# A change to a kernel

A Trainium2 kernel in raw Bass. Each change is traced through the code before it is run; then its result is given, and at the end why.

## The inputs

From the reference program:

~~~python
kernel_name = 'mk_perceiver_d1_seqx_r8_b17c1d'
~~~

The reference program's inputs, by name, type and shape:

~~~text
x: float32 [2, 128, 128]
ctx_1024: float32 [2, 2048, 128]
L0_xattn_Wq: float32 [128, 128]
L0_xattn_bq: float32 [128]
L0_xattn_Wk: float32 [128, 128]
L0_xattn_bk: float32 [128]
L0_xattn_Wv: float32 [128, 128]
L0_xattn_bv: float32 [128]
L0_xattn_Wo: float32 [128, 128]
L0_xattn_bo: float32 [128]
L0_attn_qkv_w: float32 [384, 128]
L0_attn_proj_w: float32 [128, 128]
L0_attn_proj_b: float32 [128]
L0_attn_slopes: float32 [16]
L0_ffn_keys: float32 [16, 128]
L0_ffn_w1: float32 [16, 512, 128]
L0_ffn_b1: float32 [16, 512]
L0_ffn_w2: float32 [16, 128, 512]
L0_ffn_b2: float32 [16, 128]
L0_ffn_rw: float32 [16, 128]
L0_ffn_rb: float32 [16]
~~~

## The kernel

This version passes the check below. Parts that the changes do not touch are left out, as marked.

~~~python
import numpy as np
import concourse.bass as bass
from concourse import mybir
from contextlib import ExitStack
B, S, D, H = 2, 128, 128, 16
DK = D // H
CTX = 2048
E, F, TOP = 16, 512, 4
FC = F // 128
NK = CTX // 128
PAIRS = H // 2
GH = 4
NG = H // GH
HALF = 64
M_ROWS = 3
TERM0 = 3
POS = [(0, 0), (2, 0), (0, 1), (1, 0), (0, 2), (1, 1)]
N_POS = len(POS)
PICKS = [(0, 0), (0, 2), (1, 1)]
ON_CHIP = 2
Q_ROUNDS = [(0, 1), (2, 3, 6, 7), (4, 5)]
SCALE = DK ** -0.5
LN_EPS = 1e-5
CLIP = 1e-12
MAX_BIAS = 8.0
MINUS_ONES2 = 0xBF80BF80 - (1 << 32)
def build(nc, x, ctxT, wq, wk, wv, wo, bias, bo, qkvw, projw, projb, slopes,
          keysT, w1, b1, w2, b2, rwT, rb, ident_in, blocks_in, rot_in, dist_in, tri_in, quart_in, sumrow_in, pick_in, out):
    fp32, bf16, i32 = mybir.dt.float32, mybir.dt.bfloat16, mybir.dt.int32
    ALU, ACT, AX = mybir.AluOpType, mybir.ActivationFunctionType, mybir.AxisListType
    with ExitStack() as es:
        def sb(name, shape, dt=fp32):
            return es.enter_context(nc.sbuf_tensor(name, shape, dt))
        def sem(name):
            return es.enter_context(nc.semaphore(name))
        ident = sb("ident", [128, 128])
        identb = sb("identb", [128, 128], bf16)
        blocks = sb("blocks", [128, H])
        blocksb = sb("blocksb", [128, H], bf16)
# ... lines 40 to 59 left out
        kr = sb("kr", [128, 2, 1024])
        kmx = sb("kmx", [128, B * H])
        vau = sb("vau", [128, B * NK, H, DK + 1])
        qst = sb("qst", [128, PAIRS, B * S], bf16)
        qf = sb("qf", [128, B * S])
        qr = sb("qr", [128, B * S])
        qp = sb("qp", [128, 3, B * S], bf16)
        NE = 4
        ex = sb("ex", [128, NE, 512])
        mx2 = sb("mx2", [128, B, H, 4])
        mx = sb("mx", [128, B, H])
        mxr = sb("mxr", [128, GH])
        mpad = sb("mpad", [128, 2, GH // 2, 128], bf16)
        oS = sb("oS", [128, B, 512])
        oS2 = sb("oS2", [128, 512])
        x2 = sb("x2", [128, B, D])
        v2s = sb("v2s", [128, B, H, DK + 1])
        zero = sb("zero", [128, 8])
        expo = sb("expo", [128, 64])
        st = sb("st", [128, B, 6])
        mv = sb("mv", [128, B, 2])
        rstd = sb("rstd", [128, B])
        xn = sb("xn", [128, B, D])
        xT = sb("xT", [128, B * S])
        rec = sb("rec", [128, B, H])
        cn = sb("cn", [128, B, D])
        cnT = sb("cnT", [128, B * S])
        qsq = sb("qsq", [128, B * S])
        blbk = sb("blbk", [128, H])
        kmaxc = sb("kmaxc", [B * H, 1])
        count = sb("count", [128, 1])
        fk = sb("fk", [128, 2, 128], bf16)
        fq = sb("fq", [128, 2, 2, 128], bf16)
        fv = sb("fv", [128, GH, DK + 1])
        fo = sb("fo", [128, 128])
        facc = sb("facc", [128, 128])
        sm = sb("sm", [128, B, H])
# ... lines 97 to 109 left out
        wT = sb("wT", [E, B * S])
        nrm = sb("nrm", [128, B, H])
        qbk = sb("qbk", [128, B, H])
        sumq = sb("sumq", [128, B, H])
        low = sb("low", [128, B, H])
        onec = sb("onec", [128, 128])
        flag = sb("flag", [1, 1], i32)
        parts_d = nc.dram_tensor("parts_d", [B, 3, 128, CTX], bf16).ap()
# ... lines 118 to 129 left out
        ps = es.enter_context(nc.psum_tensor("ps", [128, 8, 512], fp32))
# ... lines 131 to 135 left out
        d_wt, d_w2 = ([sem(f"d_{n}{lane}") for lane in range(2)] for n in ("w1p", "w2p"))
        d_fg, d_fc, d_fs = ([sem(f"d_{n}{b}") for b in range(B)] for n in ("fg", "fc", "fs"))
        f_C, f_Cc, f_sc, f_ex, f_max, f_pv, f_add, f_end, f_clr = ([sem(f"s_f_{n}{b}") for b in range(B)] for n in (
            "C", "Cc", "sc", "ex", "max", "pv", "add", "end", "clr"))
        s = {n: sem("s_" + n) for n in (
            "dve", "pool", "init", "rstd", "xn", "xT", "xTc", "q", "q0", "qparts", "kproj", "k0", "kr", "kparts", "kpick",
            "kset", "mxd", "qpick", "qset", "kf", "kparts1", "onesD", "onesA", "bl", "qsq",
            "ksq", "ksq1", "kn", "kmx", "v", "unitA", "redA", "mpad", "mT", "mrow", "scB", "exp", "pv", "kmxT",
            "ones", "v2", "va", "nrm", "lowa", "okc", "tab", "qkv", "rope", "qkT", "qkTc", "s2", "sc2",
            "ex2", "pT", "pTd", "pv2", "lgt", "rex", "rexd", "wts", "pb", "wTp", "wTc", "up", "gelu", "acc", "down", "b2", "b2a",
            "oS", "oT", "bnd", "cnt", "flag", "cn", "cnT", "cnTc", "o")}
        block = es.enter_context(nc.Block())
        N_CONST = 16
        LEAD = 4
        N_W, N_W1 = 8, 6
        N_WARM = 5
        N_HID = 8
        N_EARLY = 10
        SMALL_AT = {34: "sums", 36: "heads", 39: "proj", 41: "normed", 43: "qkv", 45: "qkT"}
        SELF_EXP_AT = {53: [0], 54: [1], 55: [2], 57: [3]}
        def ring_jobs():
            out = []
            for u in range(8 * B * NG):
                out.append(("unit", u))
            return out + [("pair", 0), ("pair", 1)]
        JOBS = ring_jobs()
        SLOT = {job: i % 2 for i, job in enumerate(JOBS)}
        BEFORE = {job: JOBS[i - 2] for i, job in enumerate(JOBS) if i >= 2}
        N_UNITS = 8 * B * NG
        TILES = B * NG * NK // 2
        def weight_jobs():
            out = [("turn", 0)]
            for t in range(TILES):
                out += [("exp", 2 * t), ("exp", 2 * t + 1)]
                if t % 8 == 6 and t + 2 < TILES:
                    out.append(("turn", t // 8 + 1))
                if t in SMALL_AT:
                    out.append((SMALL_AT[t], 0))
            return out
        def down_jobs():
            out = []
            for j in range(2 * B * E):
                out.append(("down", j))
                if j % E == 1:
                    out.append(("wT", j // E))
                if j % E == 2:
                    out.append(("b2", j // E))
            return out
        DJOBS = down_jobs()
        PAIR = [2 * SLOT["pair", i] for i in range(2)]
        SELF = 2 * [PAIR[0], PAIR[0] + 1, PAIR[1], PAIR[1] + 1, 4, 5, 6, 7]
        TAIL = 2 * [PAIR[1], 7]
        LOGITS = 2 * [PAIR[1] + 1, 6]
        DBANK = {job: PAIR[1] + i % 2 for i, job in enumerate(DJOBS)}
        DBEFORE = {job: DJOBS[i - 2] for i, job in enumerate(DJOBS) if i >= 2}
        V_BANK = [2, 3, 2, 3, 5, 6, 4, 5]
        K_BANK = [0, 1, 0, 1, 4, 5, 6, 4]
        EJOBS = weight_jobs()
        EBANK = {job: 4 + (i + 2) % 3 for i, job in enumerate(EJOBS)}
        EBEFORE = {job: EJOBS[i - 3] for i, job in enumerate(EJOBS) if i >= 3}
        def unit_of(u):
            g = u // 8
            return g // NG, 2 * (g % NG) + (u % 8) // 4, u % 4
# ... lines 199 to 201 left out
        SUMS_B, HEADS_B, QKV_B, QK_B, NORMS_B = 4, 7, 6, 4, 5
        CLIP_SC, CLIP_PV, CLIP_C = 5, 6, 7
        def bad_rows(eng):
            eng.wait_ge(s["flag"], 1)
            return eng.value_load(flag[0:1, 0:1], min_val=0, max_val=128)
# ... lines 207 to 224 left out
        def _(sp):
# ... lines 226 to 234 left out
            def parts_out(n):
                b, k0 = n // 2, 1024 * (n % 2)
                sp.wait_ge(s["kparts1"] if b else s["kparts"], 2 * (n % 2) + 2)
                sp.dma_start(parts_d[b, :, :, k0:k0 + 1024].rearrange("t r n -> r t n"), kp[:, n]).then_inc(d_kd[n], 16)
            def stack(b, p):
                rows = parts_d[b].rearrange("t (g pp a d) n -> t g pp a d n", g=4, pp=2, a=2)[:, p % 4, p // 4]
                for i, (t0, t1) in enumerate(PICKS):
                    for a in range(2):
                        r0 = HALF * a + TERM0 + i
                        if t0 == t1:
                            src = rows[t0, a].unsqueeze(1).broadcast_to([DK, 2, CTX])
                        else:
                            src = rows[t0:t1 + 1:t1 - t0, a].rearrange("t d n -> d t n")
                        sp.dma_start(kst[r0:r0 + 3 * 15 + 1:3, b, p, :], src).then_inc(d_kp[b][p], 16)
            parts_out(0)
            parts_out(1)
# ... lines 251 to 274 left out
            def up_weights(n):
                if n >= 2:
                    sp.wait_ge(d_wt[n % 2], 16 * (n // 2))
                sp.dma_start(w1s[:, n * E * F // N_W:(n + 1) * E * F // N_W], w1[:, n * E * F // N_W:(n + 1) * E * F // N_W])\
                    .then_inc(d_wt[n % 2], 16)
# ... lines 280 to 312 left out
        def _(pool):
            chain = [0]
            def link(ins):
                chain[0] += 1
                ins.then_inc(s["pool"], 1)
                pool.wait_ge(s["pool"], chain[0])
            def rstds(n, b0=0, b1=B):
                pool.wait_ge(s["rstd"], 2 * n + 1)
                pool.tensor_tensor(rstd[:, b0:b1], rstd[:, b0:b1], expo[:, b0:b1], ALU.pow).then_inc(s["rstd"], 1)
            pool.dma_start(blocks[:], blocks_in).then_inc(d_bl, 16)
            def ones(p0, p1):
                pool.memset(kst[:, 1, p0:p1, :].bitcast(i32), MINUS_ONES2).then_inc(s["ones"], 1)
            def max_terms(g):
                b, hs = g // NG, slice(GH * (g % NG), GH * (g % NG) + GH)
                pool.wait_ge(s["mxd"], g + 1)
                if g >= 2:
                    pool.wait_ge(s["mT"], g - 1)
                m = mpad[:, g % 2].rearrange("p r (a c) -> p (r a) c", a=2)
                link(pool.tensor_copy(m[:, :, 0], mx[:, b, hs]))
                link(pool.tensor_tensor(mxr[:], mx[:, b, hs], m[:, :, 0], ALU.subtract))
                link(pool.tensor_copy(m[:, :, 1], mxr[:]))
                pool.tensor_tensor(m[:, :, 2], mxr[:], m[:, :, 1], ALU.subtract).then_inc(s["mpad"], 1)
            def k_parts(n):
                b, c = n // NG, n % NG
                k3 = [kp[:, n // 2, t, 512 * (n % 2):512 * (n % 2) + 512] for t in range(3)]
                rest = kf[:, c]
                pool.wait_ge(s["kf"], c + 1)
                link(pool.tensor_copy(k3[0], rest))
                link(pool.tensor_tensor(rest, rest, k3[0], ALU.subtract))
                link(pool.tensor_copy(k3[1], rest))
                pool.tensor_tensor(k3[2], rest, k3[1], ALU.subtract).then_inc(s["kparts1"], 1)
            link(pool.memset(expo[:, 0:B], -0.5))
            pool.memset(expo[:, 4:5].bitcast(i32), MINUS_ONES2)
            pool.memset(expo[:, 8:8 + E], float(np.float32(np.e)))
            link(pool.memset(expo[:, 32:64], 0.5))
            pool.memset(vau[:, :, :, DK:DK + 1], 1.0)
            pool.memset(v2s[:, :, :, DK:DK + 1], 1.0)
            rstds(0)
            pool.memset(onec[:], 1.0)
            pool.memset(fq[:].rearrange("p r a n -> p (r a n)").bitcast(i32), 0)
            link(pool.memset(mpad[:].bitcast(i32), 0))
            pool.sem_inc(s["init"], 1)
            pool.wait_ge(d_id, 16)
            pool.tensor_copy(identb[:], ident[:]).then_inc(s["init"], 1)
            pool.wait_ge(d_bl, 16)
            pool.tensor_copy(blocksb[:], blocks[:])
            pool.wait_ge(d_cols, 16)
            pool.tensor_scalar(blbk[:], blocks[:], cols[:, 1:2], None, ALU.mult)
            pool.wait_ge(s["qparts"], 1)
            link(pool.tensor_tensor(qf[:], qr[:], qp[:, 0, :], ALU.add))
            pool.tensor_tensor(qsq[:], qf[:], qf[:], ALU.mult).then_inc(s["qsq"], 1)
            pool.wait_ge(s["kparts"], NG)
            ones(0, 3)
# ... lines 366 to 369 left out
            for c in range(NG):
                k2 = [kp[:, c // 2, t, 512 * (c % 2):512 * (c % 2) + 512] for t in range(2)]
                link(pool.tensor_scalar(tmp, k2[0], cols[:, 1:2], None, ALU.subtract))
                link(pool.tensor_tensor(tmp, tmp, k2[1], ALU.add))
                pool.tensor_tensor(ksq[0][:, c, :], tmp, tmp, ALU.mult).then_inc(s["ksq"], 1)
                pool.wait_ge(s["ksq"], c + 1)
                if c == 0:
# ... lines 377 to 387 left out
            pool.wait_ge(d_const, 16 * N_CONST)
            link(pool.tensor_scalar(sl8[:], slB[:], MAX_BIAS, None, ALU.mult))
            link(pool.tensor_tensor(alibi[:], dist[:].unsqueeze(1).broadcast_to([128, H, 128]),
                                    sl8[:].unsqueeze(2).broadcast_to([128, H, 128]), ALU.mult))
            max_terms(4)
            link(pool.memset(neg[:], -1.0))
            link(pool.tensor_scalar(gk[:], keys_s[:], 2.0, None, ALU.mult))
            link(pool.tensor_tensor(gk[:], gk[:], rw_s[:], ALU.add))
            link(pool.tensor_tensor(ksq2[:], keys_s[:], keys_s[:], ALU.mult))
            link(pool.tensor_tensor(xs[:], xs[:], boB[:].unsqueeze(1).broadcast_to([128, B, D]), ALU.add))
            pool.sem_inc(s["tab"], 1)
            max_terms(5)
            def bias_in(b):
                pool.wait_ge(s["xn"], 2 * b + 2)
                pool.tensor_tensor(xs[:, b, :], xs[:, b, :], pbB[:], ALU.add).then_inc(s["pb"], 1)
            def route_exp(b):
                pool.wait_ge(s["rex"], b + 1)
                pool.tensor_tensor(wr[:, b, :], expo[:, 8:8 + E], wr[:, b, :], ALU.pow).then_inc(s["rexd"], 1)
            rstds(1, 0, 1)
            max_terms(6)
            bias_in(0)
            max_terms(7)
            rstds(2, 0, 1)
            route_exp(0)
            rstds(3, 1, 2)
            bias_in(1)
            rstds(4, 1, 2)
            route_exp(1)
            pool.wait_ge(s["nrm"], 1)
            n32 = nrm[:].rearrange("p b h -> p (b h)")
            pool.tensor_tensor(n32, n32, expo[:, 32:64], ALU.pow).then_inc(s["nrm"], 1)
        @block.vector
        def _(dve):
            chain = [0]
            def link(ins):
                chain[0] += 1
                ins.then_inc(s["dve"], 1)
                dve.wait_ge(s["dve"], chain[0])
            def variances(bs):
                for b in bs:
                    last = dve.bn_stats(st[:, b, :], xs[:, b, :])
                link(last)
                for b in bs:
                    last = dve.bn_aggr(mv[:, b, :], st[:, b, :])
                link(last)
                b0, b1 = bs[0], bs[-1] + 1
                dve.tensor_scalar(rstd[:, b0:b1], mv[:, b0:b1, 1], LN_EPS, None, ALU.add).then_inc(s["rstd"], 1)
            def normed(n, bs):
                dve.wait_ge(s["rstd"], 2 * n + 2)
                if n > 2 * B:
                    link(dve.reciprocal(rstd[:, bs[0]:bs[-1] + 1], rstd[:, bs[0]:bs[-1] + 1]))
                for b in bs:
                    last = dve.tensor_scalar(xn[:, b, :], xs[:, b, :], mv[:, b, 0:1], rstd[:, b:b + 1],
                                             ALU.subtract, ALU.mult)
                last.then_inc(s["xn"], 1)
            def normed_turned(n, bs, src):
                dve.wait_ge(s["xT"], n + 1)
                dve.tensor_copy(xT[:, bs[0] * S:(bs[-1] + 1) * S], src).then_inc(s["xTc"], 1)
            def layer_norm(n):
                bs = range(B)
                variances(bs)
                normed(n, bs)
                normed_turned(n, bs, ps[:, 7, 0:B * S])
            dve.memset(kst[:, 0, ON_CHIP:4, :].bitcast(i32), MINUS_ONES2).then_inc(s["onesD"], 1)
            dve.wait_ge(d_x, 16)
            layer_norm(0)
            def k_parts(n):
                k3 = [kp[:, n // 2, t, 512 * (n % 2):512 * (n % 2) + 512] for t in range(3)]
                dve.wait_ge(s["k0"], n + 1)
                dve.scalar_tensor_tensor(out=kf[:, n], in0=ps[:, K_BANK[n], :], scalar=cols[:, 1:2], in1=k3[0],
                                         op0=ALU.add, op1=ALU.subtract).then_inc(s["kr"], 1)
                dve.wait_ge(s["kr"], n + 1)
                link(dve.tensor_copy(k3[1], kf[:, n]))
                dve.tensor_tensor(k3[2], kf[:, n], k3[1], ALU.subtract).then_inc(s["kparts"], 1)
            def q_parts():
                dve.wait_ge(s["q0"], 1)
                link(dve.scalar_tensor_tensor(out=qr[:], in0=ps[:, 7, B * S:2 * B * S], scalar=cols[:, 0:1], in1=qp[:, 0, :],
                                              op0=ALU.add, op1=ALU.subtract))
                link(dve.tensor_copy(qp[:, 1, :], qr[:]))
                dve.tensor_tensor(qp[:, 2, :], qr[:], qp[:, 1, :], ALU.subtract).then_inc(s["qparts"], 1)
            def norms_max(bank):
                dve.wait_ge(s["kn"], 1)
                dve.tensor_reduce(out=kmx[:].rearrange("p (b h) -> p b h", b=B), in_=ps[:, bank, :].rearrange("p (b c h) -> p b h c", b=B, h=H),
                                  axis=AX.X, op=ALU.max).then_inc(s["kmx"], 1)
            def norms_over_all(bank):
                dve.wait_ge(s["kmxT"], 1)
                dve.tensor_reduce(out=kmaxc[:], in_=ps[0:B * H, bank, 0:128], axis=AX.X, op=ALU.max).then_inc(s["bnd"], 1)
            def bound_terms(bank):
                dve.wait_ge(s["bnd"], 2)
                bnd = [ps[:, bank, B * H * t:B * H * (t + 1)].rearrange("p (b h) -> p b h", b=B) for t in range(3)]
                link(dve.tensor_copy(low[:], bnd[0]))
                link(dve.tensor_copy(qbk[:], bnd[2]))
                dve.scalar_tensor_tensor(out=nrm[:], in0=low[:], scalar=1.02, in1=bnd[1], op0=ALU.mult, op1=ALU.mult).then_inc(s["nrm"], 1)
            def maxima(u):
                b, pair, f = unit_of(u)
                bank = 2 * SLOT["unit", u]
                dve.wait_ge(s["unitA"], u + 1)
                dve.tensor_reduce(out=mx2[:, b, 2 * pair:2 * pair + 2, f], in_=ps[:, bank:bank + 2, :],
                                  axis=AX.X, op=ALU.max).then_inc(s["redA"], 1)
                if u % 8 == 7:
                    g = u // 8
                    hs = slice(GH * (g % NG), GH * (g % NG) + GH)
                    dve.wait_ge(s["redA"], u + 1)
                    dve.tensor_reduce(out=mx[:, b, hs], in_=mx2[:, b, hs, :], axis=AX.X, op=ALU.max).then_inc(s["mxd"], 1)
                if u == 7:
                    dve.wait_ge(s["mxd"], 1)
                    dve.wait_ge(s["init"], 1)
                    m = mpad[:, 0].rearrange("p r (a c) -> p (r a) c", a=2)
                    link(dve.tensor_copy(m[:, :, 0], mx[:, b, hs]))
                    link(dve.tensor_tensor(mxr[:], mx[:, b, hs], m[:, :, 0], ALU.subtract))
                    link(dve.tensor_copy(m[:, :, 1], mxr[:]))
                    dve.tensor_tensor(m[:, :, 2], mxr[:], m[:, :, 1], ALU.subtract).then_inc(s["mpad"], 1)
            def normalise(b, bank):
                r = b % B
                o = ps[:, bank, :].rearrange("p (n g c) -> p n g c", n=NG, g=GH)
                r4 = rec[:, r, :].rearrange("p (n g) -> p n g", n=NG)
                link(dve.reciprocal(r4, o[:, :, :, DK]))
                dve.tensor_tensor(cn[:, r, :].rearrange("p (n g d) -> p n g d", n=NG, g=GH), o[:, :, :, 0:DK],
                                  r4.unsqueeze(3).broadcast_to([128, NG, GH, DK]), ALU.mult).then_inc(s["cn"], 1)
            def sums_in(b, bank):
                dve.wait_ge(s["oT"], 2 * b + 1)
                link(dve.tensor_copy(sumq[:, b, :].rearrange("p (n g) -> p n g", n=NG),
                                     ps[:, bank, :].rearrange("p (n g c) -> p n g c", n=NG, g=GH)[:, :, :, DK]))
            def lowest():
                dve.wait_ge(s["nrm"], 2)
                dve.wait_ge(s["mxd"], 2 * NG)
                link(dve.tensor_tensor(low[:], qbk[:], nrm[:], ALU.subtract))
                dve.tensor_tensor(low[:], low[:], mx[:], ALU.subtract).then_inc(s["lowa"], 1)
            def check():
                dve.wait_ge(s["okc"], 1)
                link(dve.scalar_tensor_tensor(out=qbk[:], in0=sumq[:], scalar=1.01 * CLIP, in1=nrm[:],
                                              op0=ALU.mult, op1=ALU.is_le))
                dve.tensor_reduce(out=count[:], in_=qbk[:].rearrange("p b h -> p (b h)"), axis=AX.X, op=ALU.min).then_inc(s["cnt"], 1)
            def flagged(bank):
                dve.wait_ge(s["cnt"], 2)
                dve.tensor_scalar(flag[:], ps[0:1, bank, 0:1], -1.0, 128.0, ALU.mult, ALU.add).then_inc(s["flag"], 1)
            def clip_sums(b):
                dve.memset(facc[:], 0.0).then_inc(f_clr[b], 1)
                with dve.Fori(0, NG) as n:
                    dve.wait_ge(f_C[b], n + 1)
                    dve.tensor_scalar(fC, ps[:, CLIP_C, :], CLIP, None, ALU.mult).then_inc(f_Cc[b], 1)
                    with dve.Fori(0, NK) as c:
                        it = n * NK + c
                        dve.wait_ge(f_Cc[b], n + 1)
                        dve.wait_ge(f_clr[b], n + 1)
                        dve.wait_ge(f_ex[b], it + 1)
# ... lines 534 to 543 left out
            def heads_turned(b, bank):
                r = b % B
                dve.wait_ge(s["cnT"], 2 * b + 1)
                dve.tensor_scalar(cnT[:, r * S:(r + 1) * S], ps[:, bank, 0:128], cols[:, 2:3], None, ALU.add).then_inc(s["cnTc"], 1)
            def project_in(b, stage, src):
                dve.wait_ge(s["o"], 2 * b + stage + 1)
                if stage:
                    dve.wait_ge(s["pb"], b + 1)
                r = b % B
                link(dve.tensor_tensor(xs[:, r, :], xs[:, r, :], src, ALU.add))
                variances([r])
            def rotate(b, bank):
                dve.wait_ge(s["qkv"], b + 1)
                qk = ps[:, bank, 0:2 * D].rearrange("p (h a d) -> p h a d", h=2 * H, a=2)
                t, u = (rope[b][:, n].rearrange("p (h a d) -> p h a d", h=2 * H, a=2) for n in range(2))
# ... lines 559 to 566 left out
            def qk_turned(b, bank):
                dve.wait_ge(s["qkT"], b + 1)
                dve.tensor_copy(qT[:, b % B, :], ps[:, bank, 0:128])
                dve.tensor_tensor(kq[:, b % B], ps[:, bank, 128:256].unsqueeze(1).broadcast_to([128, GH, 128]),
                                  quart[:].unsqueeze(2).broadcast_to([128, GH, 128]), ALU.mult).then_inc(s["qkTc"], 1)
            def self_unit(u):
                b, hs = u // NG, slice(GH * (u % NG), GH * (u % NG) + GH)
                dve.wait_ge(s["s2"], u + 1)
                link(dve.scalar_tensor_tensor(out=sc[b][:, hs, :].rearrange("p h k -> p (h k)"), in0=ps[:, SELF[u], :], scalar=SCALE,
                                              in1=alibi[:, hs, :].rearrange("p h k -> p (h k)"), op0=ALU.mult, op1=ALU.add))
                link(dve.tensor_reduce(out=sm[:, b % B, hs], in_=sc[b][:, hs, :], axis=AX.X, op=ALU.max))
                if b % B == 0:
                    dve.tensor_tensor(sc[b][:, hs, :], sc[b][:, hs, :], sm[:, 0, hs].unsqueeze(2).broadcast_to([128, GH, 128]),
                                      ALU.subtract).then_inc(s["sc2"], 1)
                else:
                    dve.tensor_scalar(sm[:, 1, hs], sm[:, 1, hs], -1.0, None, ALU.mult).then_inc(s["sc2"], 1)
            def weights_back(u):
                dve.wait_ge(s["pT"], u + 1)
                dve.tensor_copy(pT[u // NG][:, 4 * (u % NG):4 * (u % NG) + 4, :],
                                ps[:, SELF[u], :].rearrange("p (h k) -> p h k", h=4)).then_inc(s["pTd"], 1)
            def heads_turned2(b):
                dve.wait_ge(s["cnT"], 2 * b + 2)
                r = b % B
                dve.tensor_copy(cnT[:, r * S:(r + 1) * S], ps[:, TAIL[b], 0:128]).then_inc(s["cnTc"], 1)
            def normalise2(b):
                dve.wait_ge(s["oT"], 2 * b + 2)
                normalise(b, SELF[NG * b + 1])
            def sums2(b):
                dve.wait_ge(s["pv2"], b + 1)
                dve.tensor_copy(oS2[:], ps[:, SELF[NG * b], :]).then_inc(s["oS"], 1)
# ... lines 597 to 601 left out
            def small(kind, bank):
                if kind == "sums":
                    sums_in(0, bank)
                    normalise(0, bank)
                if kind == "heads":
                    heads_turned(0, bank)
                if kind == "proj":
                    dve.wait_ge(s["tab"], 1)
                    project_in(0, 0, ps[:, bank, 0:128])
                if kind == "normed":
                    normed_turned(1, [0], ps[:, bank, 0:128])
                if kind == "qkv":
                    rotate(0, bank)
                if kind == "qkT":
                    qk_turned(0, bank)
            for u in range(N_UNITS):
                t = u - 8 - LEAD
                if t in SMALL_AT:
                    small(SMALL_AT[t], EBANK[SMALL_AT[t], 0])
                maxima(u)
                if u == 52:
                    normed(1, [0])
            gt, eq = rankw
            def logits_in(b):
                r = b % B
                link(dve.tensor_tensor(x2[:, b % B], xn[:, b % B], xn[:, b % B], ALU.mult))
                link(dve.tensor_reduce(out=x2s[:, r:r + 1], in_=x2[:, b % B], axis=AX.X, op=ALU.add))
                dve.wait_ge(s["lgt"], b + 1)
                link(dve.tensor_scalar(lg[:, b % B], ps[:, LOGITS[b], 0:E], x2s[:, r:r + 1], None, ALU.subtract))
                link(dve.tensor_reduce(out=lmx[:, r:r + 1], in_=lg[:, b % B], axis=AX.X, op=ALU.max))
                dve.tensor_scalar(wr[:, b % B], lg[:, b % B], lmx[:, r:r + 1], None, ALU.subtract).then_inc(s["rex"], 1)
            def ranks(b):
                f_ = lg[:, b % B].unsqueeze(1).broadcast_to([128, E, E])
                e_ = lg[:, b % B].unsqueeze(2).broadcast_to([128, E, E])
                dve.tensor_tensor(gt[:, b % B], f_, e_, ALU.is_gt)
                link(dve.tensor_tensor(eq[:, b % B], f_, e_, ALU.is_equal))
                link(dve.tensor_tensor(eq[:, b % B], eq[:, b % B], tri[:], ALU.mult))
                link(dve.tensor_tensor(gt[:, b % B], gt[:, b % B], eq[:, b % B], ALU.add))
                link(dve.tensor_reduce(out=rk[:, b % B], in_=gt[:, b % B], axis=AX.X, op=ALU.add))
            def route(b):
                r = b % B
                dve.wait_ge(s["rexd"], b + 1)
                link(dve.scalar_tensor_tensor(out=wr[:, b % B], in0=rk[:, b % B], scalar=TOP - 0.5, in1=wr[:, b % B], op0=ALU.is_lt, op1=ALU.mult))
                link(dve.tensor_reduce(out=wsum[:, r:r + 1], in_=wr[:, b % B], axis=AX.X, op=ALU.add))
                link(dve.reciprocal(wsum[:, r:r + 1], wsum[:, r:r + 1]))
                dve.tensor_scalar(wr[:, b % B], wr[:, b % B], wsum[:, r:r + 1], None, ALU.mult).then_inc(s["wts"], 1)
            def weighted(j):
                b, e = j // E, j % E
# ... lines 650 to 655 left out
                dve.scalar_tensor_tensor(out=xs[:, r, :], in0=ps[:, DBANK["down", j], 0:D], scalar=wr[:, r, e:e + 1],
                                         in1=xs[:, r, :], op0=ALU.mult, op1=ALU.add).then_inc(s["acc"], 1)
                if e == 1:
                    dve.wait_ge(s["wTp"], b + 1)
# ... lines 660 to 771 left out
        def _(act):
# ... lines 773 to 785 left out
            def k_first(u):
                act.wait_ge(s["kproj"], u + 1)
                act.activation(kp[:, u // 2, 0, 512 * (u % 2):512 * (u % 2) + 512], ps[:, K_BANK[u], :], ACT.Identity,
                               bias=cols[:, 1:2]).then_inc(s["k0"], 1)
            def k_plain(u):
                act.wait_ge(s["kproj"], u + 1)
                act.wait_ge(s["kparts"], u - NG + 1)
                act.activation(kf[:, u - NG], ps[:, K_BANK[u], :], ACT.Identity, bias=cols[:, 1:2]).then_inc(s["kf"], 1)
                act.activation(ksq[1][:, u - NG, :], ps[:, K_BANK[u], :], ACT.Square).then_inc(s["ksq1"], 1)
            def q_first():
                act.wait_ge(s["q"], 1)
                act.activation(qp[:, 0, :], ps[:, 7, B * S:2 * B * S], ACT.Identity, bias=cols[:, 0:1]).then_inc(s["q0"], 1)
            def k_set(c):
                act.wait_ge(s["kpick"], c + 1)
                act.activation(kst[:, 0, 0:ON_CHIP, 512 * c:512 * c + 512], ps[:, 4:6, :], ACT.Identity, bias=cols[:, 3:4]).then_inc(s["kset"], 1)
            def q_set(i):
                act.wait_ge(s["qpick"], i + 1)
                if i == 1:
                    act.activation(qst[:].rearrange("p (h g) n -> p h g n", g=4)[:, :, 2:4, :],
                                   ps[:, 6:8, :].rearrange("p g (h n) -> p h g n", h=2), ACT.Copy).then_inc(s["qset"], 1)
                else:
                    act.activation(qst[:, 2 * i:2 * i + 2, :], ps[:, 6:8, 0:B * S], ACT.Copy).then_inc(s["qset"], 1)
            def v_piece(n, bank):
                act.wait_ge(s["v"], n + 1)
                act.activation(vau[:, 4 * n:4 * n + 4, :, 0:DK], ps[:, bank, :].rearrange("p (c h d) -> p c h d", c=4, h=H),
                               ACT.Copy).then_inc(s["va"], 1)
            k_first(0)
            k_first(1)
            q_first()
            k_set(0)
            k_first(2)
            q_set(0)
            k_first(3)
            v_piece(0, V_BANK[0])
            k_set(1)
            v_piece(1, V_BANK[1])
            k_set(2)
            v_piece(2, V_BANK[2])
            k_set(3)
            v_piece(3, V_BANK[3])
            q_set(1)
            q_set(2)
            for n in range(NG):
                k_plain(NG + n)
            for n in range(NG, 2 * NG):
                v_piece(n, V_BANK[n])
            def least():
                act.wait_ge(s["lowa"], 1)
                act.activation(nrm[:], low[:], ACT.Exp, scale=SCALE).then_inc(s["okc"], 1)
            def clip_exps(b):
                with act.Fori(0, NG * NK) as it:
                    act.wait_ge(f_sc[b], it + 1)
                    act.activation(fe, ps[:, CLIP_SC, :], ACT.Exp, scale=SCALE).then_inc(f_ex[b], 1)
            def self_exp(u):
                act.wait_ge(s["sc2"], u + 1)
                b, hs = u // NG, slice(GH * (u % NG), GH * (u % NG) + GH)
                if b % B == 0:
                    act.activation(sc[b][:, hs, :], sc[b][:, hs, :], ACT.Exp).then_inc(s["ex2"], 1)
                else:
                    for h in range(GH * (u % NG), GH * (u % NG) + GH):
                        last = act.activation(sc[b][:, h, :], sc[b][:, h, :], ACT.Exp, bias=sm[:, 1, h:h + 1])
                    last.then_inc(s["ex2"], 1)
            def rows(g):
                b, r = g // NG, 2 * (g % NG)
                bank = EBANK["turn", g]
                act.wait_ge(s["mT"], g + 1)
                for a in range(2):
                    last = act.activation(
                        qst[HALF * a:HALF * a + M_ROWS, r:r + 2, b * S:(b + 1) * S],
                        ps[HALF * a:HALF * a + M_ROWS, bank, 0:128].bitcast(bf16).rearrange("p (r n) -> p r n", r=2), ACT.Copy)
                last.then_inc(s["mrow"], 1)
            def exps(t, a):
                e = 2 * t + a
                act.wait_ge(s["scB"], e + 1)
                if t >= 2:
                    act.wait_ge(s["pv"], t - 1)
                act.activation(ex[:, e % NE, :], ps[:, EBANK["exp", e], :], ACT.Exp, scale=SCALE).then_inc(s["exp"], 1)
            rows(0)
            for t in range(TILES):
                exps(t, 0)
                exps(t, 1)
                if t % 8 == 6 and t + 2 < TILES:
                    rows(t // 8 + 1)
                for u in SELF_EXP_AT.get(t, []):
                    self_exp(u)
                if t == TILES // 2:
                    act.wait_ge(s["pv"], TILES // 2)
                    act.activation(oS[:, 0, :], ps[:, 7, :], ACT.Copy).then_inc(s["oS"], 1)
            act.wait_ge(d_const, 16 * N_CONST)
            def gelu(j):
                e = j % E
                act.wait_ge(s["up"], j + 1)
                if j >= N_HID:
                    act.wait_ge(s["down"], j - N_HID + 1)
                for n in range(FC):
                    act.activation(hid[j % N_HID][:, n, :], ps[:, SELF[j % 2], 128 * n:128 * n + 128], ACT.Gelu,
                                   bias=b1s[:, FC * e + n:FC * e + n + 1]).then_inc(s["gelu"], 1)
            for j in range(N_EARLY):
                gelu(j)
            for u in range(NG, 2 * NG):
                self_exp(u)
            for j in range(N_EARLY, B * E):
                gelu(j)
                if j == 26:
                    least()
            def spread_root(n, b):
                act.wait_ge(s["rstd"], 2 * n + 1)
                act.activation(rstd[:, b:b + 1], rstd[:, b:b + 1], ACT.Sqrt).then_inc(s["rstd"], 1)
            def route_exp(b):
                act.wait_ge(s["rex"], b + 1)
                act.activation(wr[:, b % B], wr[:, b % B], ACT.Exp).then_inc(s["rexd"], 1)
            with act.If(bad_rows(act)):
                for b in range(B, 2 * B):
                    clip_exps(b % B)
                    spread_root(2 * b + 1, b % B)
                    for u in range(NG * b, NG * b + NG):
                        self_exp(u)
                    spread_root(2 * b + 2, b % B)
                    route_exp(b)
                    for j in range(E * b, E * b + E):
                        gelu(j)
        @block.tensor
        def _(pe):
            cTf = cT[:].rearrange("p b k -> p (b k)")
            def norms(bank):
                pe.wait_ge(d_bl, 16)
                pe.wait_ge(s["qsq"], 1)
                pe.wait_ge(s["ksq"], NG)
                pe.wait_ge(s["ksq1"], NG)
                for b in range(B):
                    for c in range(NK):
                        c0 = H * (NK * b + c)
                        last = pe.matmul(ps[:, bank, c0:c0 + H], ksq[b][:, c // 4, 128 * (c % 4):128 * (c % 4) + 128], blocksb[:],
                                         start=True, stop=True)
                last.then_inc(s["kn"], 1)
            def norms_turned(bank):
                pe.wait_ge(s["kmx"], 1)
                pe.transpose(ps[0:B * H, bank, 0:128], kmx[:], ident[:]).then_inc(s["kmxT"], 1)
            def bound(bank):
                pe.wait_ge(s["bnd"], 1)
                for b in range(B):
                    c0 = H * b
                    pe.matmul(ps[:, bank, c0:c0 + H], qsq[:, b * S:(b + 1) * S], blocks[:], start=True, stop=True)
                    c0 += 2 * B * H
                    pe.matmul(ps[:, bank, c0:c0 + H], qf[:, b * S:(b + 1) * S], blbk[:], start=True, stop=True)
                pe.matmul(ps[:, bank, B * H:2 * B * H], kmaxc[:].broadcast_to([B * H, 128]), ident[0:B * H, 0:B * H], start=True, stop=True)\
                    .then_inc(s["bnd"], 1)
            def keys(u):
                pe.wait_ge(d_c[[0, 1, 2, 2, 3, 3, 4, 4][u]], 16)
                if u in (2, 3):
                    pe.wait_ge(s["kr"], u - 1)
                pe.matmul(ps[:, K_BANK[u], :], wks[:], cTf[:, 512 * u:512 * u + 512], start=True, stop=True)\
                    .then_inc(s["kproj"], 1)
            def vals(n):
                bank = V_BANK[n]
                for j in range(4):
                    c = 4 * n + j
                    last = pe.matmul(ps[:, bank, 128 * j:128 * j + 128], cTf[:, 128 * c:128 * c + 128], wvs[:],
                                     start=True, stop=True)
                last.then_inc(s["v"], 1)
            def key_rows(c):
                pe.wait_ge(s["kparts"], c + 1)
                if c:
                    pe.wait_ge(s["kset"], c)
                for t in range(3):
                    for p in range(ON_CHIP):
                        q = slice(32 * p, 32 * p + 32)
                        last = pe.matmul(ps[:, 4 + p, :], picks[q, 1, 0, t, :], kp[q, c // 2, t, 512 * (c % 2):512 * (c % 2) + 512],
                                         start=(t == 0), stop=(t == 2), tile_position=(32 * p, 0))
                last.then_inc(s["kpick"], 1)
# ... lines 956 to 968 left out
            def queries():
                pe.wait_ge(s["xTc"], 1)
                pe.wait_ge(d_wq, 16)
                pe.matmul(ps[:, 7, B * S:2 * B * S], wqs[:], xT[:], start=True, stop=True).then_inc(s["q"], 1)
            def turn_first():
                pe.wait_ge(s["xn"], 1)
                pe.wait_ge(d_id, 16)
                for b in range(B):
                    last = pe.transpose(ps[:, 7, b * S:(b + 1) * S], xn[:, b, :], ident[:])
                last.then_inc(s["xT"], 1)
            def slot_free(job):
                if job in BEFORE:
                    kind, i = BEFORE[job]
                    if kind == "unit":
                        pe.wait_ge(s["redA"], i + 1)
            def bank_free(job):
                if job in EBEFORE:
                    kind, i = EBEFORE[job]
                    if kind == "exp":
                        pe.wait_ge(s["exp"], i + 1)
                    elif kind == "turn":
                        pe.wait_ge(s["mrow"], i + 1)
                    elif kind == "sums":
                        pe.wait_ge(s["cn"], 1)
                    elif kind == "heads":
                        pe.wait_ge(s["cnTc"], 1)
                    elif kind == "proj":
                        pe.wait_ge(s["rstd"], 3)
                    elif kind == "normed":
                        pe.wait_ge(s["xTc"], 2)
                    elif kind == "qkv":
                        pe.wait_ge(s["v2"], 1)
                    elif kind == "qkT":
                        pe.wait_ge(s["qkTc"], 1)
            def unit(u):
# ... lines 1004 to 1014 left out
                    pe.wait_ge(d_kp[b][pair], 16 * N_POS)
                slot_free(("unit", u))
                for a in range(2):
                    half = slice(HALF * a, HALF * a + HALF)
                    last = pe.matmul(ps[:, bank + a, :], qst[half, pair, b * S:(b + 1) * S],
                                     kst[half, b, pair, 512 * f:512 * f + 512], start=True, stop=True,
                                     tile_position=(HALF * a, 0))
                last.then_inc(s["unitA"], 1)
            def fill(n):
                pe.wait_ge(s["init"], 1)
                for _ in range(n):
                    pe.matmul(ps[:, 7, :], fq[:, 0, 0, :], kst[:, 0, ON_CHIP, 0:512], start=True, stop=True)
            def turn(g):
                pe.wait_ge(s["mpad"], g + 1)
                if g == 0:
                    pe.wait_ge(s["init"], 2)
                    pe.wait_ge(s["va"], NG + 2)
                bank_free(("turn", g))
                for r in range(2):
                    last = pe.transpose(ps[:, EBANK["turn", g], 64 * r:64 * r + 64].bitcast(bf16), mpad[:, g % 2, r, :], identb[:])
                last.then_inc(s["mT"], 1)
            def scores(t):
                g, c0 = t // 8, 2 * (t % 8)
                b, r0 = g // NG, 2 * (g % NG)
                if c0 == 0:
                    pe.wait_ge(s["mrow"], g + 1)
                if t == 0:
                    pe.wait_ge(s["va"], 2 * NG)
                bank_free(("exp", 2 * t))
                bank_free(("exp", 2 * t + 1))
                last = [None, None]
                for c in range(2):
                    for r in range(2):
                        for a in range(2):
                            half = slice(HALF * a, HALF * a + HALF)
                            col = 128 * (2 * c + r)
                            last[a] = pe.matmul(ps[:, EBANK["exp", 2 * t + a], col:col + 128],
                                                kst[half, b, r0 + r, 128 * (c0 + c):128 * (c0 + c) + 128],
                                                qst[half, r0 + r, b * S:(b + 1) * S], start=True, stop=True,
                                                tile_position=(HALF * a, 0))
                last[0].then_inc(s["scB"], 1)
                last[1].then_inc(s["scB"], 1)
            def values(t):
                g = t // 8
                b, hg = g // NG, g % NG
                pe.wait_ge(s["exp"], 2 * t + 2)
                if g % NG == 0 and t % 2 == 0:
                    pe.wait_ge(s["va"], NG * b + (t % 8) // 2 + 1)
# ... lines 1063 to 1073 left out
            for n in range(N_WARM):
                pe.matmul(ps[:, 3, :], kst[:, 0, ON_CHIP, 0:128], kst[:, 0, ON_CHIP, 0:512], start=True, stop=True)
            turn_first()
            pe.wait_ge(d_wk, 16)
# ... lines 1078 to 1127 left out
            unit(11)
            def turn_sums(sums, bank):
                for n in range(NG):
                    last = pe.transpose(ps[:, bank, 128 * n:128 * n + 128], sums[:, 128 * n:128 * n + 128], ident[:])
                return last
            def sums_out(b, bank):
                pe.wait_ge(s["oS"], 2 * b + 1)
                if b:
                    pe.wait_ge(s["exp"], 2 * TILES)
                turn_sums(oS[:, b], bank).then_inc(s["oT"], 1)
            def count_good(bank):
                pe.wait_ge(s["cnt"], 1)
                pe.matmul(ps[0:1, bank, 0:1], count[:], onec[:, 0:1], start=True, stop=True).then_inc(s["cnt"], 1)
            def clip_sums(b):
                pe.wait_ge(d_const, 16 * N_CONST)
# ... lines 1143 to 1165 left out
            def turn_heads(b, bank):
                pe.wait_ge(s["cn"], 2 * b + 1)
                pe.transpose(ps[:, bank, 0:128], cn[:, b % B, :], ident[:]).then_inc(s["cnT"], 1)
            def project_out(b, dst):
                pe.wait_ge(s["cnTc"], 2 * b + 1)
                pe.wait_ge(d_const, 16 * N_CONST)
                pe.matmul(dst, cnT[:, (b % B) * S:(b % B + 1) * S], wos[:], start=True, stop=True).then_inc(s["o"], 1)
            def turn_normed(b, dst):
                pe.wait_ge(s["xn"], 2 * b + 2)
                pe.transpose(dst, xn[:, b % B, :], ident[:]).then_inc(s["xT"], 1)
            def project_qkv(b, bank):
                pe.wait_ge(s["xTc"], 2 * b + 2)
                pe.matmul(ps[:, bank, 0:3 * D], xT[:, (b % B) * S:(b % B + 1) * S], qkvs[:], start=True, stop=True).then_inc(s["qkv"], 1)
            def turn_qk(b, bank):
                pe.wait_ge(s["rope"], b + 1)
                for a in range(2):
                    last = pe.transpose(ps[:, bank, 128 * a:128 * a + 128], rope[b][:, 2, 128 * a:128 * a + 128], ident[:])
                last.then_inc(s["qkT"], 1)
            def scores2(u):
                b, n = u // NG, u % NG
                r = slice(32 * n, 32 * n + 32)
                if n == 0:
                    pe.wait_ge(s["qkTc"], b + 1)
                if n == 2:
                    pe.wait_ge(s["v2"], b + 1)
                if u == NG + 1:
                    pe.wait_ge(s["kmx"], 1)
                pe.matmul(ps[:, SELF[u], :], qT[r, b % B, :], kq[r, b % B].rearrange("p h k -> p (h k)"),
                          start=True, stop=True, tile_position=(32 * n, 0)).then_inc(s["s2"], 1)
            def turn_weights(u):
                pe.wait_ge(s["ex2"], u + 1)
                for j in range(GH):
                    last = pe.transpose(ps[:, SELF[u], 128 * j:128 * j + 128], sc[u // NG][:, GH * (u % NG) + j, :], ident[:])
                last.then_inc(s["pT"], 1)
            def attend(u):
                b, n = u // NG, u % NG
                pe.wait_ge(s["pTd"], u + 1)
                for j in range(GH):
                    last = pe.matmul(ps[32 * j:32 * j + DK + 1, SELF[NG * b], 128 * n:128 * n + 128], v2s[:, b % B, GH * n + j, :],
                                     pT[b][:, GH * n + j, :], start=True, stop=True, tile_position=(0, 32 * j))
                if n == NG - 1:
                    last.then_inc(s["pv2"], 1)
            def turn_sums2(b):
                pe.wait_ge(s["oS"], 2 * b + 2)
                turn_sums(oS2, SELF[NG * b + 1]).then_inc(s["oT"], 1)
            def turn_heads2(b):
                pe.wait_ge(s["cn"], 2 * b + 2)
                pe.transpose(ps[:, TAIL[b], 0:128], cn[:, b % B, :], ident[:]).then_inc(s["cnT"], 1)
            def project_out2(b):
                pe.wait_ge(s["cnTc"], 2 * b + 2)
                pe.matmul(ps[:, TAIL[b], 128:256], cnT[:, (b % B) * S:(b % B + 1) * S], projs[:], start=True, stop=True).then_inc(s["o"], 1)
            def turn_normed2(b):
                pe.wait_ge(s["xn"], 2 * b + 3)
                pe.transpose(ps[:, TAIL[b], 256:384], xn[:, b % B, :], ident[:]).then_inc(s["xT"], 1)
            def small(kind):
                job = (kind, 0)
                bank = EBANK[job]
                bank_free(job)
                if kind == "sums":
                    sums_out(0, bank)
                if kind == "heads":
                    turn_heads(0, bank)
                if kind == "proj":
                    project_out(0, ps[:, bank, 0:128])
                if kind == "normed":
                    turn_normed(0, ps[:, bank, 0:128])
                if kind == "qkv":
                    project_qkv(0, bank)
                if kind == "qkT":
                    turn_qk(0, bank)
# ... lines 1236 to 1290 left out
            def logits_fixed(b):
                bank = LOGITS[b]
                pe.wait_ge(s["tab"], 1)
                pe.matmul(ps[:, bank, 0:E], neg[:], ksq2[:], start=True, stop=False)
                pe.matmul(ps[:, bank, 0:E], onec[0:1, :], rb_s[:], start=False, stop=False)
            def logits(b):
                pe.wait_ge(s["xTc"], 2 * b + 3)
                pe.matmul(ps[:, LOGITS[b], 0:E], xT[:, (b % B) * S:(b % B + 1) * S], gk[:], start=False, stop=True).then_inc(s["lgt"], 1)
            def down_free(job):
                if job in DBEFORE:
                    kind, i = DBEFORE[job]
                    pe.wait_ge(s["acc"] if kind == "down" else s["wTc"] if kind == "wT" else s["b2a"], i + 1)
# ... lines 1303 to 1315 left out
            def routes_turned(b):
                pe.wait_ge(s["wts"], b + 1)
                down_free(("wT", b))
                pe.transpose(ps[0:E, DBANK["wT", b], 0:S], wr[:, b % B, :], ident[:]).then_inc(s["wTp"], 1)
            def biases(b):
                pe.wait_ge(s["wTc"], b + 1)
                down_free(("b2", b))
                pe.matmul(ps[:, DBANK["b2", b], 0:D], wT[:, (b % B) * S:(b % B + 1) * S], b2s[:], start=True, stop=True).then_inc(s["b2"], 1)
            def lower(j):
                down(j)
                if j % E == 1:
                    routes_turned(j // E)
                if j % E == 2:
                    biases(j // E)
            def expert(j):
                lower(j)
                if j + 2 < B * E:
                    up(j + 2)
# ... lines 1334 to 1425 left out
ROWS = np.arange(D).reshape(2, 4, 2, DK).transpose(1, 0, 2, 3).reshape(D)
def pick_tables():
    t = np.zeros((4, 2, 2, DK, 2, 2, 3, 128), np.int16)
    for pp in range(2):
        for a in range(2):
            for d in range(DK):
                for pos, terms in enumerate(POS):
                    for side in range(2):
                        t[:, pp, a, d, side, pp, terms[side], HALF * a + TERM0 + N_POS * d + pos] = 0x3F80
    return t.reshape(128, -1).view(np.int32)
def shape_tables():
# ... lines 1437 to 1445 left out
    quart = np.tile(np.repeat(np.eye(GH, dtype=np.float32), DK, axis=0), (NG, 1))
# ... lines 1447 to 1449 left out
def kernel(**inputs):
# ... lines 1451 to 1473 left out
    for name, a in arrays.items():
        feed["in_" + name] = _np.ascontiguousarray(a)
        args.append(nc.dram_tensor("in_" + name, a.shape, _mybir.dt.from_np(a.dtype), kind="ExternalInput").ap())
    args.append(nc.dram_tensor("out_x", (B, S, D), _mybir.dt.float32, kind="ExternalOutput").ap())
# ... lines 1478 to 1480 left out
~~~

## The check

Each version is built for the chip and then run in the instruction-level simulator with its race detector on. The run must end, and the outputs must be finite and agree with the reference within bounds. A version can fail by a data race, a semaphore race, a deadlock, NaN or inf, wrong values, a read of memory that it has not written, or a refusal by the build. The simulator fills memory that was never written with NaN and refuses most reads of bytes that still belong to an earlier tile.

## Change 1, to the kernel above

~~~diff
--- before.py
+++ after.py
@@ -151,7 +151,7 @@
         N_WARM = 5
         N_HID = 8
         N_EARLY = 10
-        SMALL_AT = {34: "sums", 36: "heads", 39: "proj", 41: "normed", 43: "qkv", 45: "qkT"}
+        SMALL_AT = {34: "sums", 36: "heads", 39: "proj", 41: "normed", 43: "qkv", 47: "qkT"}
         SELF_EXP_AT = {53: [0], 54: [1], 55: [2], 57: [3]}
         def ring_jobs():
             out = []
@@ -416,6 +416,10 @@
             pool.wait_ge(s["nrm"], 1)
             n32 = nrm[:].rearrange("p b h -> p (b h)")
             pool.tensor_tensor(n32, n32, expo[:, 32:64], ALU.pow).then_inc(s["nrm"], 1)
+            pool.wait_ge(s["nrm"], 2)
+            pool.memset(expo[:, 32:64], float(np.float32(np.e)))
+            pool.wait_ge(s["lowa"], 1)
+            pool.tensor_tensor(n32, expo[:, 32:64], low[:].rearrange("p b h -> p (b h)"), ALU.pow).then_inc(s["okc"], 1)
         @block.vector
         def _(dve):
             chain = [0]
@@ -512,7 +516,8 @@
                 dve.wait_ge(s["nrm"], 2)
                 dve.wait_ge(s["mxd"], 2 * NG)
                 link(dve.tensor_tensor(low[:], qbk[:], nrm[:], ALU.subtract))
-                dve.tensor_tensor(low[:], low[:], mx[:], ALU.subtract).then_inc(s["lowa"], 1)
+                link(dve.tensor_tensor(low[:], low[:], mx[:], ALU.subtract))
+                dve.tensor_scalar(low[:], low[:], SCALE, None, ALU.mult).then_inc(s["lowa"], 1)
             def check():
                 dve.wait_ge(s["okc"], 1)
                 link(dve.scalar_tensor_tensor(out=qbk[:], in0=sumq[:], scalar=1.01 * CLIP, in1=nrm[:],
@@ -619,7 +624,7 @@
                 if t in SMALL_AT:
                     small(SMALL_AT[t], EBANK[SMALL_AT[t], 0])
                 maxima(u)
-                if u == 52:
+                if u == 51:
                     normed(1, [0])
             gt, eq = rankw
             def logits_in(b):
@@ -829,9 +834,6 @@
                 k_plain(NG + n)
             for n in range(NG, 2 * NG):
                 v_piece(n, V_BANK[n])
-            def least():
-                act.wait_ge(s["lowa"], 1)
-                act.activation(nrm[:], low[:], ACT.Exp, scale=SCALE).then_inc(s["okc"], 1)
             def clip_exps(b):
                 with act.Fori(0, NG * NK) as it:
                     act.wait_ge(f_sc[b], it + 1)
@@ -849,11 +851,8 @@
                 b, r = g // NG, 2 * (g % NG)
                 bank = EBANK["turn", g]
                 act.wait_ge(s["mT"], g + 1)
-                for a in range(2):
-                    last = act.activation(
-                        qst[HALF * a:HALF * a + M_ROWS, r:r + 2, b * S:(b + 1) * S],
-                        ps[HALF * a:HALF * a + M_ROWS, bank, 0:128].bitcast(bf16).rearrange("p (r n) -> p r n", r=2), ACT.Copy)
-                last.then_inc(s["mrow"], 1)
+                act.activation(qst[:, r:r + 2, b * S:(b + 1) * S], ps[:, bank, 0:2 * S].rearrange("p (r n) -> p r n", r=2),
+                               ACT.Copy).then_inc(s["mrow"], 1)
             def exps(t, a):
                 e = 2 * t + a
                 act.wait_ge(s["scB"], e + 1)
@@ -871,6 +870,7 @@
                 if t == TILES // 2:
                     act.wait_ge(s["pv"], TILES // 2)
                     act.activation(oS[:, 0, :], ps[:, 7, :], ACT.Copy).then_inc(s["oS"], 1)
+            act.activation(zero[:, B:2 * B], zero[:, 0:B], ACT.Gelu)
             act.wait_ge(d_const, 16 * N_CONST)
             def gelu(j):
                 e = j % E
@@ -886,8 +886,6 @@
                 self_exp(u)
             for j in range(N_EARLY, B * E):
                 gelu(j)
-                if j == 26:
-                    least()
             def spread_root(n, b):
                 act.wait_ge(s["rstd"], 2 * n + 1)
                 act.activation(rstd[:, b:b + 1], rstd[:, b:b + 1], ACT.Sqrt).then_inc(s["rstd"], 1)
@@ -1030,8 +1028,10 @@
                     pe.wait_ge(s["init"], 2)
                     pe.wait_ge(s["va"], NG + 2)
                 bank_free(("turn", g))
+                bank, b, r0 = EBANK["turn", g], g // NG, 2 * (g % NG)
+                pe.matmul(ps[:, bank, 0:2 * S], identb[:], qst[:, r0:r0 + 2, b * S:(b + 1) * S], start=True, stop=False)
                 for r in range(2):
-                    last = pe.transpose(ps[:, EBANK["turn", g], 64 * r:64 * r + 64].bitcast(bf16), mpad[:, g % 2, r, :], identb[:])
+                    last = pe.matmul(ps[:, bank, S * r:S * r + S], mpad[:, g % 2, r, :], identb[:], start=False, stop=(r == 1))
                 last.then_inc(s["mT"], 1)
             def scores(t):
                 g, c0 = t // 8, 2 * (t % 8)
~~~

### Trace

1. Hunks, in order.
- `SMALL_AT`: "qkT" moves from t=45 to t=47, so `EJOBS`, `EBANK` and `EBEFORE` shift after t=45.
- Pool tail: new wait on `nrm`≥2, memset of `expo[:, 32:64]` to e, wait on `lowa`≥1, and a pow into `nrm` that increments `okc`.
- `lowest()`: the second subtract is linked, and a scale by `SCALE` on `low` now carries `lowa`.
- DVE loop: `normed(1, [0])` moves from u=52 to u=51.
- ACT: `least()` and its call at j==26 go.
- `rows(g)`: two narrow copies become one copy of 128 rows × 2 × 128 from fp32 `ps[:, bank, 0:2 * S]`.
- ACT: a Gelu from `zero[:, 0:2]` to `zero[:, 2:4]`.
- PE `turn(g)`: an identity matmul of `qst`, then two accumulating matmuls of `mpad`.

2. "qkT" at 47. The job order becomes exp 92, exp 93, turn 6, exp 94, exp 95, qkT, exp 96, exp 97, exp 98. Banks rotate by three and `bank_free` looks three jobs back. qkT follows turn 6 (`mrow`≥7), and exp 98 follows qkT (`qkTc`≥1). Both PE and DVE read the same `EBANK`. The DVE serves t=47 at u=47+8+4=59, inside the 64 units. Before that, rotate runs at u=55, and the PE's `turn_qk` waits for `rope`≥1.

3. Could scores2(0) or self_exp(0) now precede the transposed q and k? `scores2` has `pe.wait_ge(s["qkTc"], b + 1)`, and self_exp(0) sits at t=53, after 47. The placement of `scores2` is in left-out lines (self_first). It uses bank `SELF[0]`, a ring bank still used by units up to u=63, which by the DVE's offset belong to t≤51. The printed lines show no cycle.

4. `normed` at u=51. In that iteration t=39, so `small("proj")` runs first. Its `variances([0])` makes `rstd` 3. Pool's `rstds(1, 0, 1)` waits for 3 and makes it 4, and `normed(1, [0])` waits for 2·1+2=4. Can Pool be blocked on a later unit? Before that call stands `max_terms(5)`, which needs `mxd`≥6, given at u=47, and `mT`≥4 from turn(3). `max_terms(6)`, which needs u=55, comes after. No cycle. `xn` reaches 2 and `turn_normed(0)` waits for 2.

5. `turn(g)`, values. The first matmul has stationary `identb` and moving `qst[:, r0:r0+2, ...]`: K=128, N=256, 1 KiB of one bank. It copies `qst` exactly, since bf16 times 1 plus zeros is exact in fp32. Then `mpad.T @ identb` adds the transposed terms for r=0 (columns 0–127) and r=1 (128–255). Columns of `mpad` other than 0–2 and 64–66 are zero from the linked memset. The target rows of `qst` must be zero first. `pick_tables` fills rows from `HALF * a + TERM0` up, so `q_set` copied zeros into 0–2 and 64–66. The sum therefore equals the former contents of every row.

6. `turn(g)`, written bits. `start=True` clears the bank's bits and sets columns 0–255; both later matmuls have `start=False` and add. Per the Trainium skill's PSUM page, the stop flag has no observable effect, so r=0 without its own stop is harmless there. All operands are bf16 and the output is fp32, which is legal.

7. `rows(g)`, overwriting all of `qst`. Which readers remain? Units of group g read exactly pairs r0, r0+1 of batch b. Group 0: units 0–7; group 3: 24–31; group 7: 56–63. Turn g waits for `mpad` g+1, which follows `mxd`, `redA` and `unitA` of those units. The ACT write waits for `mT` g+1, after the PE's reads, and `scores` waits for `mrow` g+1. The region of another group is disjoint. The bank comes free through `mrow` as before. This chain closes.

8. Gelu on `zero`. Nothing after it in the printed code reads `zero[:, 2:4]`. The writer of `zero[:, 0:2]` is not in the printed lines; ACT's opening lines are left out, so no finding is drawn from it.

9. `lowest()`. The chain is subtract (linked), subtract (linked), scale with `lowa`. The new exponent is SCALE·low, so e to that power equals the old Exp with `scale=SCALE`. Pool reads `low` after `lowa`, and writes `nrm` after the DVE's linked read of it. `check()` waits for `okc`≥1, now given by Pool alone; the old ACT giver is gone with its call, so there is one increment and one meaning.

10. Pool tail, write after read. The first pow reads `expo[:, 32:64]` = 0.5 and makes `nrm` 2. `pool.wait_ge(s["nrm"], 2)` holds the memset until it has completed. Nothing else printed reads columns 32–63; `route_exp` uses 8–23.

11. Pool tail, read after write. `pool.memset(expo[:, 32:64], float(np.float32(np.e)))` has no `then_inc` and no `link`. The next Pool engine instruction is the pow whose base is `expo[:, 32:64]`. Does the wait between them cover the memset? `lowa` is incremented by the DVE scale, whose chain starts from `nrm`≥2 and `mxd`≥8. `nrm` 2 came from the first pow, before the memset was issued. Nothing in that chain depends on the memset's completion.

12. Does queue order cover it? The Trainium skill's GPSIMD page says completion does not hold back the next Pool instruction. Its reported stale reads concern partitions of a different core, while here each core reads its own partitions. On the other hand, the kernel puts a semaphore on such pairs even with identical partitions: `link(pool.memset(expo[:, 0:B], -0.5))` before `rstds(0)`, and `link(pool.tensor_copy(m[:, :, 0], ...))` before the subtract. An unlinked memset such as `expo[:, 8:8 + E]` is followed by later linked Pool instructions before its reader. Here no instruction stands between writer and reader, so no semaphore event orders the two accesses.

13. Weighing. The turn rewrite closes through `mpad`, `mT` and `mrow`; the moved jobs keep their frees; the new `okc` path gives right values if the memset lands first. The gap in step 11 exists on every schedule, since the wait's increment never descends from the memset. The forecast is a data race on `expo[:, 32:64]` between the memset and the last pow on Pool. The residual doubt is whether the detector accepts same-core order on Pool.

Verdict before the run: it fails with a data race (chance of passing: 20 in 100).

### Result

The version failed with a data race.

~~~text
RaceCondition: Single-core race (core 0)
READ(expo) without proper synchronization with prior op WRITE(expo) which is Pool instruction #113, but this READ is only synchronized with Pool instructions through #112.
Prior Instruction I-746 :  PL Memset wait:S[s_nrm]>=2 out=[dt.float32@expo_set+32:[[64, 128], [1, 32]]] mode=Const constant=1076754516 
Current Instruction I-748 :  PL TensorTensor wait:S[s_lowa]>=1 out=[dt.float32@nrm_set:[[32, 128], [1, 32]]] in=[dt.float32@expo_set+32:[[64, 128], [1, 32]], dt.float32@low_set:[[32, 128], [1, 32]]] op=AluOpType.pow  update:S[s_okc]++1
~~~

## Trying a fix

Step 11 found this fault. Pool instruction #113 is the memset I-746 of `expo[:, 32:64]`; the reader is the pow I-748, synchronized with Pool only through #112, because its wait on `s_lowa` never descends from the memset. A repair must make Pool wait on the memset's own increment, which `link` does.

~~~diff
--- before.py
+++ after.py
@@ -418,5 +418,5 @@
             pool.tensor_tensor(n32, n32, expo[:, 32:64], ALU.pow).then_inc(s["nrm"], 1)
             pool.wait_ge(s["nrm"], 2)
-            pool.memset(expo[:, 32:64], float(np.float32(np.e)))
+            link(pool.memset(expo[:, 32:64], float(np.float32(np.e))))
             pool.wait_ge(s["lowa"], 1)
             pool.tensor_tensor(n32, expo[:, 32:64], low[:].rearrange("p b h -> p (b h)"), ALU.pow).then_inc(s["okc"], 1)
~~~

`link` raises `pool` by one when the memset completes and Pool waits for that count before the last pow, so the read follows the write. The chain count is kept by `link`, and the memset depends only on `nrm`, so no cycle arises. Remaining risks are faults hidden behind the first: the Gelu on `zero`, the omitted placement of the self-attention scores beside the later "qkT", and the moved `normed`. Chance of passing: 77 in 100.

The patched version passed the check.

The pass confirms the missing wait as the fault. `link` cures it with a real completion wait; only Pool's freedom to reach the `lowa` wait before the memset ends is given up. "Must" is too strong: `pool.memset(expo[:, 8:8 + E], ...)`, already e, has no increment and is covered by the next linked memset. A base broadcast from those columns is an untested alternative. The patched version was not run on a chip.

## Why change 1 failed

The rule behind the message: a Pool read needs a wait that covers the earlier Pool write, or an explicit drain between them. The GPSIMD page adds that completion does not hold back the next Pool instruction. Before the change, `link(pool.memset(expo[:, 32:64], 0.5))` covered the printed write of these columns, and ACT's `least()` took the exponential without reading `expo`.

Harm on a chip is unclear: both operands start at partition 0, so each core reads what it wrote itself, while the page's measured stale reads concern a different core. Not run on a chip.

The trace in hindsight. The forecast was right, and by the right cause; step 11 decided it. One detail of step 3 is false: `SLOT` alternates, so bank `SELF[0]` is bank 0 and its last ring user is unit 62, not 63. The step's conclusion does not depend on it. Steps 3 and 8 leaned on left-out lines: where `scores2` is placed, and who writes `zero[:, 0:2]`. Step 5 also assumes zero rows in `qst`, and the PE code that produces what `q_set` copies is left out. The result settles step 13's doubt: the checker does not accept Pool queue order between a write and a read on the same partitions. The patched version keeps the turn rewrite, the moved jobs, the Gelu on `zero` and the scaling in `lowest()` unchanged, so in the simulator those raise no fault.

To carry over. When a Pool instruction is added that writes an operand of a following Pool instruction, trace the wait between them back to its increment, and check that this increment comes, directly or through other engines, from the new write or from a Pool compute instruction after it (not from a bare `sem_inc` or nop), and not only from an instruction before it.
